# Layer-norm statistics moved one step further ahead, with four-slot rings for the row statistics and the load and loop bounds shifted to match

A Trainium2 kernel in raw Bass, reviewed for correctness before it was run.

## The reference

~~~python
import numpy as np
import jax
import jax.numpy as jnp
def _softmax(x, axis=-1):
    return jax.nn.softmax(x, axis=axis)
def _gelu(x):
    return jax.nn.gelu(x, approximate=True)
def _silu(x):
    return jax.nn.silu(x)
def _sigmoid(x):
    return jax.nn.sigmoid(x)
def _layernorm(x, axis=-1, eps=1e-05):
    m = jnp.mean(x, axis=axis, keepdims=True)
    v = jnp.var(x, axis=axis, keepdims=True)
    return (x - m) / jnp.sqrt(v + eps)
def _scatter_add(tgt, idx, src, axis=0):
    return tgt.at[idx].add(src)
def _segment_sum(src, seg, n):
    return jax.ops.segment_sum(src, seg, n)
kernel_name = 'mk_adj_preln_d1_adj_r2_c2107b'
def setup_inputs(seed: int=0):
    np.random.seed(seed)
    _w = jnp.asarray
    def _rec_inputs():
        import jax
        import jax.numpy as jnp
        _gk = jax.random.key(seed)
        x = -0.0001538 + 1 * jax.random.normal(jax.random.fold_in(_gk, 1), (128, 128, 384), jnp.float32)
        _a = jax.random.bernoulli(jax.random.fold_in(_gk, 2), 0.03125, (128, 128, 128))
        _a = jnp.logical_or(_a, jnp.eye(128, dtype=bool))
        adj = _a
        return (x, adj)
    x, adj = _rec_inputs()
    def _L0_gnn_setup():
        import jax, jax.numpy as jnp
        import numpy as np
        B, S, H = (4, 1024, 384)
        NUM_HEADS = 6
        HEAD_SIZE = H // NUM_HEADS
        NEG = -9000000000000000.0
        def _heads(x):
            b, s, _ = x.shape
            return x.reshape(b, s, NUM_HEADS, HEAD_SIZE).transpose(0, 2, 1, 3)
        key = jax.random.key(seed)
        ks = jax.random.split(key, 10)
        seq_inputs = jax.random.normal(ks[0], (B, S, H), dtype=jnp.float32)
        gm = jax.random.randint(ks[1], (B, S, S), 0, 2) > 0
        graph_mask = gm | jnp.eye(S, dtype=bool)[None]
        sc = 1.0 / np.sqrt(H)
        Wq = jax.random.normal(ks[2], (H, H), dtype=jnp.float32) * sc
        bq = jnp.zeros((H,), dtype=jnp.float32)
        Wk = jax.random.normal(ks[3], (H, H), dtype=jnp.float32) * sc
        bk = jnp.zeros((H,), dtype=jnp.float32)
        Wv = jax.random.normal(ks[4], (H, H), dtype=jnp.float32) * sc
        bv = jnp.zeros((H,), dtype=jnp.float32)
        Wf = jax.random.normal(ks[5], (H, H), dtype=jnp.float32) * sc
        bf = jnp.zeros((H,), dtype=jnp.float32)
        return {'seq_inputs': seq_inputs, 'Wq': Wq, 'bq': bq, 'Wk': Wk, 'bk': bk, 'Wv': Wv, 'bv': bv, 'Wf': Wf, 'bf': bf, 'graph_mask': graph_mask}
    _L0_gnn_all = _L0_gnn_setup()
    _L0_gnn_in = {k: v for k, v in _L0_gnn_all.items() if k in ('Wq', 'bq', 'Wk', 'bk', 'Wv', 'bv', 'Wf', 'bf')}
    del _L0_gnn_all
    return {'x': x, 'adj': adj, 'L0_gnn_Wq': _L0_gnn_in['Wq'], 'L0_gnn_bq': _L0_gnn_in['bq'], 'L0_gnn_Wk': _L0_gnn_in['Wk'], 'L0_gnn_bk': _L0_gnn_in['bk'], 'L0_gnn_Wv': _L0_gnn_in['Wv'], 'L0_gnn_bv': _L0_gnn_in['bv'], 'L0_gnn_Wf': _L0_gnn_in['Wf'], 'L0_gnn_bf': _L0_gnn_in['bf']}
def reference(x, adj, L0_gnn_Wq, L0_gnn_bq, L0_gnn_Wk, L0_gnn_bk, L0_gnn_Wv, L0_gnn_bv, L0_gnn_Wf, L0_gnn_bf):
    import jax
    import jax.numpy as jnp
    def _L0_gnn_ref(seq_inputs, Wq, bq, Wk, bk, Wv, bv, Wf, bf, graph_mask):
        import jax, jax.numpy as jnp
        import numpy as np
        B, S, H = (4, 1024, 384)
        NUM_HEADS = 6
        HEAD_SIZE = H // NUM_HEADS
        NEG = -9000000000000000.0
        def _heads(x):
            b, s, _ = x.shape
            return x.reshape(b, s, NUM_HEADS, HEAD_SIZE).transpose(0, 2, 1, 3)
        q = _heads(seq_inputs @ Wq + bq)
        k = _heads(seq_inputs @ Wk + bk)
        v = _heads(seq_inputs @ Wv + bv)
        scores = jnp.einsum('bhqd,bhkd->bhqk', q, k) / np.sqrt(HEAD_SIZE)
        bias = jnp.where(graph_mask, 0.0, NEG)[:, None]
        probs = jax.nn.softmax(scores + bias, axis=-1)
        ctx = jnp.einsum('bhqk,bhkd->bhqd', probs, v)
        ctx = ctx.transpose(0, 2, 1, 3).reshape(seq_inputs.shape[0], seq_inputs.shape[1], H)
        return ctx @ Wf + bf
    h = jnp.maximum(_layernorm(x, axis=-1), 0.0)
    x = x + _L0_gnn_ref(h, L0_gnn_Wq, L0_gnn_bq, L0_gnn_Wk, L0_gnn_bk, L0_gnn_Wv, L0_gnn_bv, L0_gnn_Wf, L0_gnn_bf, adj)
    return x
_drawn_inputs = setup_inputs
def setup_inputs(seed=0):
    import zlib
    import numpy as np
    out = dict(_drawn_inputs(seed))
    spreads = {'L0_gnn_bq': (0.0, 0.67),
     'L0_gnn_bk': (0.0, 0.8),
     'L0_gnn_bv': (0.0, 0.1),
     'L0_gnn_bf': (0.0, 0.1)}
    factors = {}
    for name, (base, spread) in spreads.items():
        noise = np.random.default_rng([zlib.crc32(name.encode()), seed]).standard_normal(out[name].shape)
        drawn = base * np.exp(spread * noise) if base else spread * noise
        out[name] = jnp.asarray(drawn.astype(out[name].dtype))
    for name, factor in factors.items():
        out[name] = (out[name] * factor).astype(out[name].dtype)
    return out
~~~

## The kernel before

This version passed the check below.

~~~python
from contextlib import ExitStack
import concourse.bass as bass
from concourse import mybir
F32 = mybir.dt.float32
F32R = mybir.dt.float32r
U8 = mybir.dt.uint8
ALU = mybir.AluOpType
ACT = mybir.ActivationFunctionType
P = 128
RING = 8
GROUP = 4
LEAD_N = 9
LEAD_H = 8
LEAD_V = 4
LEAD_X = 4
NORM_EPS = 1e-5
MASKED = 9000000000000000.0
def bass_preln_graph_attention(nc, x, adj, Wq, bq, Wk, bk, Wv, bv, Wf, bf, out):
    B, S, H = x.shape
    C = H // P
    D = 64
    NH = H // D
    HALF = NH // 2
    ROOT = 0.125
    O_RING = 4
    TILES = 2 * C
    SHARE = [[0], [1, 2], [3, 4], [5]]
    assert S == P and H == C * P and C == 3 and D * NH == H and B % RING == 0
    START, FIRST = -LEAD_N, GROUP
    LOOPS = (B - LEAD_N - FIRST) // RING
    SPLIT_W = START + 2
    AFTER, END = FIRST + RING * LOOPS, B + 1
    with ExitStack() as ctx:
        def sb(name, shape, dt=F32):
            return ctx.enter_context(nc.sbuf_tensor(name, shape, dt))
        def psum(name, shape):
            return ctx.enter_context(nc.psum_tensor(name, shape, F32))
        def sem(name):
            return ctx.enter_context(nc.semaphore(name))
        w_raw = sb("w_raw", [P, 4, C, H])
        w_hi = sb("w_hi", [P, 4, C, H], F32R)
        w_lo = sb("w_lo", [P, 4, C, H], F32R)
        bias_qk = sb("bias_qk", [P, TILES])
        bv_rows = sb("bv_rows", [P, H])
        bf_rows = sb("bf_rows", [P, H])
        ident = sb("ident", [P, P])
        minus_half = sb("minus_half", [P, 1])
        x_in = sb("x_in", [P, RING, H])
        x_bf = sb("x_bf", [P, RING, H])
        h_rows = sb("h_rows", [P, 2, H])
        hT_hi = sb("hT_hi", [P, C, RING, P], F32R)
        hT_lo = sb("hT_lo", [P, C, RING, P], F32R)
        qkT = sb("qkT", [P, TILES, 2, GROUP * P])
        v_rows = sb("v_rows", [P, RING, H])
        adj_in = sb("adj_in", [P, 2, GROUP, P], U8)
        mask = sb("mask", [P, 2, P])
        neg_scores = sb("neg_scores", [P, NH, P])
        neg_max = sb("neg_max", [P, NH])
        probs = sb("probs", [P, NH, P])
        row_sum = sb("row_sum", [P, NH])
        inv_sum = sb("inv_sum", [P, NH])
        probs_n = sb("probs_n", [P, NH, P])
        pT = sb("pT", [P, 2, NH, P])
        cT_hi = sb("cT_hi", [P, 2, C, P], F32R)
        cT_lo = sb("cT_lo", [P, 2, C, P], F32R)
        out_rows = sb("out_rows", [P, O_RING, H])
        bn = sb("bn", [P, 2, 6])
        mean_var = sb("mean_var", [P, 2, 2])
        var_eps = sb("var_eps", [P, 2, 1])
        rstd = sb("rstd", [P, 2, 1])
        shift = sb("shift", [P, 2, 1])
        ps_even = psum("ps_even", [P, 512])
        ps_odd = psum("ps_odd", [P, 512])
        ps_pT = psum("ps_pT", [P, 2, 512])
        ps_ctx = psum("ps_ctx", [P, 512])
        ps_hT = psum("ps_hT", [P, 512])
        ps_v = psum("ps_v", [P, 512])
        ps_qk = psum("ps_qk", [P, 512])
        w_loaded = [sem(f"w_loaded{i}") for i in range(4)]
        b_loaded = sem("b_loaded")
        x_loaded = [sem(f"x_loaded{i}") for i in range(RING)]
        adj_loaded = [sem(f"adj_loaded{i}") for i in range(2)]
        out_stored = [sem(f"out_stored{i}") for i in range(O_RING)]
        zeroed = sem("zeroed")
        consts_ready = sem("consts_ready")
        w_hi_ready = sem("w_hi_ready")
        w_lo_ready = sem("w_lo_ready")
        bn_done = sem("bn_done")
        moments = sem("moments")
        var_ready = sem("var_ready")
        rstd_done = sem("rstd_done")
        norm_ready = sem("norm_ready")
        h_ready = sem("h_ready")
        hT_ready = sem("hT_ready")
        hT_hi_ready = sem("hT_hi_ready")
        hT_split = sem("hT_split")
        qk_ready = sem("qk_ready")
        qk_drained = sem("qk_drained")
        v_ready = sem("v_ready")
        v_drained = sem("v_drained")
        x_bf_ready = sem("x_bf_ready")
        mask_ready = sem("mask_ready")
        scores_ready = sem("scores_ready")
        masked = sem("masked")
        exp_done = sem("exp_done")
        inv_ready = sem("inv_ready")
        probs_ready = sem("probs_ready")
        pT_ready = sem("pT_ready")
        pT_drained = sem("pT_drained")
        ctx_ready = sem("ctx_ready")
        cT_hi_ready = sem("cT_hi_ready")
        cT_split = sem("cT_split")
        proj_ready = sem("proj_ready")
        out_ready = sem("out_ready")
        pool_passed, dve_passed = sem("pool_passed"), sem("dve_passed")
        adj_rows = adj
        W_V, W_Q, W_K, W_F = range(4)
        w_dram = [w.rearrange("(c p) n -> p c n", p=P) for w in (Wv, Wq, Wk, Wf)]
        def count(it, s, per=1, plus=0):
            return it * (RING * per) + (s * per + plus)
        def lap(it, s, ring=RING):
            return it * (RING // ring) + (s // ring + 1)
        def wait(eng, semaphore, value):
            if not isinstance(value, int) or value > 0:
                eng.wait_ge(semaphore, value)
        def held(eng, value):
            return value if isinstance(value, int) else eng.snap(value)
        def inside(it, s):
            return not isinstance(it, int) or 0 <= s < B
        def run(eng, step):
            for s in range(START, FIRST):
                step(0, s)
            with eng.Fori(0, LOOPS) as it:
                for s in range(FIRST, FIRST + RING):
                    step(it, s)
            for s in range(AFTER, END):
                step(0, s)
        def group_tiles(it, s):
            g = s // GROUP + 1
            if isinstance(it, int) and not 0 <= g < B // GROUP:
                return []
            return [(t, it * (2 * TILES) + (g * TILES + t)) for t in SHARE[s % GROUP]]
        def out_bank(s):
            return (ps_v, ps_qk)[len(SHARE[s % GROUP]) - 1]
        def tiles_before(it, s, place):
            s -= 1
            while len(SHARE[s % GROUP]) <= place:
                s -= 1
            g = s // GROUP + 1
            return it * (2 * TILES) + (g * TILES + SHARE[s % GROUP][place] + 1)
        block = ctx.enter_context(nc.Block())
        @block.sync
        def _(sp):
            LEAD = 12
            def at(it, s):
                return held(sp, count(it, s))
            def load_x(it, s):
                if inside(it, s):
                    here = at(it, s)
                    wait(sp, x_bf_ready, count(it, s, plus=1 - RING))
                    wait(sp, h_ready, count(it, s, plus=1 - RING))
                    sp.dma_start(x_in[:, s % RING, :], x[bass.ds(here, 1), :, :].rearrange("b p n -> (b p) n")).then_inc(x_loaded[s % RING], 16)
            def load_adj(it, s):
                if inside(it, s) and s % GROUP == 0:
                    here, made = at(it, s), held(sp, count(it, s, plus=-GROUP))
                    if not isinstance(it, int):
                        sp.wait_ge(adj_loaded[s // GROUP % 2], 16)
                    wait(sp, mask_ready, made)
                    sp.dma_start(adj_in[:, s // GROUP % 2, :, :], adj_rows[:, bass.ds(here, GROUP), :]).then_inc(adj_loaded[s // GROUP % 2], 16)
            def store(it, s):
                here = at(it, s)
                wait(sp, out_ready, count(it, s, plus=1))
                sp.dma_start(out[bass.ds(here, 1), :, :].rearrange("b p n -> (b p) n"), out_rows[:, s % O_RING, :]).then_inc(out_stored[s % O_RING], 16)
            for s in range(LEAD):
                load_x(0, s)
                if s < LEAD - GROUP:
                    load_adj(0, s)
            loops = (B - LEAD) // RING
            with sp.Fori(0, loops) as it:
                for s in range(RING):
                    store(it, s)
                    load_x(it, s + LEAD)
                    load_adj(it, s + LEAD - GROUP)
            for s in range(RING * loops, B):
                store(0, s)
                load_x(0, s + LEAD)
                load_adj(0, s + LEAD - GROUP)
            for i in range(O_RING):
                sp.wait_ge(out_stored[i], 16 * (B // O_RING))
        @block.gpsimd
        def _(pool):
            pool.memset(ident[:], 0.0).then_inc(zeroed, 1)
            pool.memset(minus_half[:], -0.5).then_inc(consts_ready, 1)
            pool.wait_ge(zeroed, 1)
            pool.affine_select(out=ident[:], in_=ident[:], compare_op=ALU.not_equal, fill=1.0, base=0,
                               pattern=[[-1, P]], channel_multiplier=1).then_inc(consts_ready, 1)
            pool.wait_ge(consts_ready, 2)
            def norm_factors(it, s):
                if not inside(it, s):
                    return
                r = s % 2
                wait(pool, h_ready, count(it, s, plus=-1))
                wait(pool, var_ready, count(it, s, plus=1))
                pool.tensor_tensor(rstd[:, r, :], var_eps[:, r, :], minus_half[:], ALU.pow).then_inc(rstd_done, 1)
                wait(pool, rstd_done, count(it, s, plus=1))
                pool.sem_inc(pool_passed)
                pool.tensor_scalar(shift[:, r, :], mean_var[:, r, 0:1], rstd[:, r, :], -1.0, ALU.mult, ALU.mult).then_inc(norm_ready, 1)
            def make_mask(it, s):
                if not inside(it, s):
                    return
                wait(pool, masked, count(it, s - 2, NH, NH))
                wait(pool, adj_loaded[s // GROUP % 2], lap(it, s) * 16)
                pool.sem_inc(pool_passed)
                pool.tensor_scalar(mask[:, s % 2, :], adj_in[:, s // GROUP % 2, s % GROUP, :], -1.0,
                                   MASKED / ROOT, ALU.add, ALU.mult).then_inc(mask_ready, 1)
            def add_bf(it, s):
                if not inside(it, s):
                    return
                if isinstance(it, int) and s == 0:
                    pool.wait_ge(b_loaded, 64)
                wait(pool, out_ready, count(it, s, plus=1 - RING))
                wait(pool, x_loaded[s % RING], lap(it, s) * 16)
                pool.tensor_tensor(x_bf[:, s % RING, :], x_in[:, s % RING, :], bf_rows[:], ALU.add).then_inc(x_bf_ready, 1)
            def normalise(it, s):
                if not inside(it, s):
                    return
                wait(pool, pT_ready, count(it, s))
                wait(pool, inv_ready, count(it, s, plus=1))
                pool.sem_inc(pool_passed)
                for h in range(NH):
                    last = pool.tensor_scalar(probs_n[:, h, :], probs[:, h, :], inv_sum[:, h:h + 1], 1.0,
                                              ALU.mult, ALU.mult)
                last.then_inc(probs_ready, 1)
            def step(it, s):
                norm_factors(it, s + LEAD_N)
                make_mask(it, s + 1)
                add_bf(it, s + LEAD_X)
                normalise(it, s)
            run(pool, step)
        @block.scalar
        def _(act):
            act.dma_start(w_raw[:, W_V, :, :], w_dram[W_V]).then_inc(w_loaded[W_V], 16)
            act.dma_start(w_raw[:, W_Q, :, :], w_dram[W_Q]).then_inc(w_loaded[W_Q], 16)
            with nc.allow_non_contiguous_dma("biases, a column for each chunk of features"):
                act.dma_start(bias_qk[:, 0:C], bq.rearrange("(c p) -> p c", p=P)).then_inc(b_loaded, 16)
                act.dma_start(bias_qk[:, C:TILES], bk.rearrange("(c p) -> p c", p=P)).then_inc(b_loaded, 16)
            act.dma_start(bv_rows[:], bv.rearrange("(a n) -> a n", a=1).broadcast_to([P, H])).then_inc(b_loaded, 16)
            act.dma_start(bf_rows[:], bf.rearrange("(a n) -> a n", a=1).broadcast_to([P, H])).then_inc(b_loaded, 16)
            act.dma_start(w_raw[:, W_K, :, :], w_dram[W_K]).then_inc(w_loaded[W_K], 16)
            act.dma_start(w_raw[:, W_F, :, :], w_dram[W_F]).then_inc(w_loaded[W_F], 16)
            def layer_norm(it, s):
                if not inside(it, s):
                    return
                wait(act, hT_ready, count(it, s, plus=-1))
                wait(act, x_loaded[s % RING], lap(it, s) * 16)
                wait(act, norm_ready, count(it, s, plus=1))
                act.activation(h_rows[:, s % 2, :], x_in[:, s % RING, :], ACT.Relu,
                               bias=shift[:, s % 2, :], scale=rstd[:, s % 2, :]).then_inc(h_ready, 1)
            def exps(it, s):
                if not inside(it, s):
                    return
                wait(act, probs_ready, count(it, s))
                for h in range(NH):
                    wait(act, masked, count(it, s, NH, h + 1))
                    last = act.activation(probs[:, h, :], neg_scores[:, h, :], ACT.Exp,
                                          bias=neg_max[:, h:h + 1], scale=-1.0, accum_out=row_sum[:, h:h + 1])
                last.then_inc(exp_done, 1)
            def hT_to_hi(it, s):
                if not inside(it, s):
                    return
                wait(act, hT_ready, count(it, s, plus=1))
                act.activation(hT_hi[:, :, s % RING, :], ps_hT[:, 0:H].rearrange("p (c n) -> p c n", c=C),
                               ACT.Copy).then_inc(hT_hi_ready, 1)
            def drain_qk(it, s):
                for place, (t, number) in enumerate(group_tiles(it, s)):
                    if isinstance(it, int) and number == 0:
                        act.wait_ge(b_loaded, 64)
                    wait(act, qk_ready, number + 1)
                    act.activation(qkT[:, t, (s // GROUP + 1) % 2, :], (ps_qk, ps_v)[place][:, :], ACT.Identity,
                                   bias=bias_qk[:, t:t + 1]).then_inc(qk_drained, 1)
            def drain_pT(it, s):
                if not inside(it, s):
                    return
                wait(act, pT_ready, count(it, s, plus=1))
                act.activation(pT[:, s % 2, :, :].rearrange("p (b h) n -> p b (h n)", b=2), ps_pT[:, :, 0:HALF * P],
                               ACT.Copy).then_inc(pT_drained, 1)
            def step(it, s):
                exps(it, s)
                layer_norm(it, s + LEAD_N)
                drain_qk(it, s)
                hT_to_hi(it, s + LEAD_H)
                drain_pT(it, s)
                if isinstance(it, int) and s - SPLIT_W in range(4):
                    i = s - SPLIT_W
                    act.wait_ge(w_loaded[i], 16)
                    act.activation(w_hi[:, i, :, :], w_raw[:, i, :, :], ACT.Copy).then_inc(w_hi_ready, 1)
            run(act, step)
        @block.tensor
        def _(pe):
            pe.wait_ge(consts_ready, 2)
            def three_passes(o, hi, lo, w_hi_part, w_lo_part, stationary_w=False):
                n = 0
                for c in range(C):
                    for a, w in ((hi, w_hi_part), (hi, w_lo_part), (lo, w_hi_part)):
                        lhsT, rhs = (w(c), a(c)) if stationary_w else (a(c), w(c))
                        last = pe.matmul(o, lhsT, rhs, start=(n == 0), stop=(n == 3 * C - 1))
                        n += 1
                return last
            def scores(it, s):
                if not inside(it, s):
                    return
                g = s // GROUP
                if s % GROUP == 0:
                    wait(pe, qk_drained, it * (2 * TILES) + (g + 1) * TILES)
                wait(pe, masked, count(it, s, NH))
                j = (s % GROUP) * P
                for h in range(NH):
                    rows = slice(D * (h % 2), D * (h % 2) + D)
                    bank = (ps_even, ps_odd)[h % 2]
                    last = pe.matmul(bank[:, (h // 2) * P:(h // 2 + 1) * P],
                                     qkT[rows, h // 2, g % 2, j:j + P], qkT[rows, C + h // 2, g % 2, j:j + P],
                                     start=True, stop=True)
                last.then_inc(scores_ready, 1)
            def context(it, s):
                if not inside(it, s):
                    return
                wait(pe, v_drained, count(it, s, plus=1))
                wait(pe, cT_split, count(it, s))
                wait(pe, pT_drained, count(it, s, plus=1))
                for h in range(NH):
                    o = D * (h % 2)
                    last = pe.matmul(ps_ctx[o:o + D, (h // 2) * P:(h // 2 + 1) * P],
                                     v_rows[:, s % RING, h * D:(h + 1) * D], pT[:, s % 2, h, :],
                                     start=True, stop=True)
                last.then_inc(ctx_ready, 1)
            def transpose_h(it, s):
                if not inside(it, s):
                    return
                wait(pe, hT_split, count(it, s))
                wait(pe, h_ready, count(it, s, plus=1))
                for c in range(C):
                    last = pe.transpose(ps_hT[:, c * P:(c + 1) * P], h_rows[:, s % 2, c * P:(c + 1) * P], ident[:])
                last.then_inc(hT_ready, 1)
            def project_v(it, s):
                if not inside(it, s):
                    return
                step_s = s - LEAD_V
                if isinstance(it, int) and s == 0:
                    pe.wait_ge(w_lo_ready, W_V + 1)
                wait(pe, v_drained, count(it, s))
                wait(pe, out_ready, count(it, step_s - 1))
                wait(pe, qk_drained, tiles_before(it, step_s, 1))
                wait(pe, hT_split, count(it, s, plus=1))
                r = s % RING
                three_passes(ps_v[:, 0:H], lambda c: hT_hi[:, c, r, :], lambda c: hT_lo[:, c, r, :],
                             lambda c: w_hi[:, W_V, c, :], lambda c: w_lo[:, W_V, c, :]).then_inc(v_ready, 1)
            def project_qk(it, s):
                g = s // GROUP + 1
                slots = slice(g % 2 * GROUP, g % 2 * GROUP + GROUP)
                for place, (t, number) in enumerate(group_tiles(it, s)):
                    if t == 0:
                        wait(pe, hT_split, count(it, g * GROUP, plus=GROUP))
                    if place:
                        wait(pe, v_drained, count(it, s + LEAD_V, plus=1))
                    else:
                        wait(pe, qk_drained, tiles_before(it, s, 0))
                    i, m = (W_Q, W_K)[t // C], t % C
                    if isinstance(it, int) and g == 0:
                        pe.wait_ge(w_lo_ready, i + 1)
                    cols = slice(m * P, (m + 1) * P)
                    three_passes(ps_qk[:, :] if place == 0 else ps_v[:, :],
                                 lambda c: hT_hi[:, c, slots, :], lambda c: hT_lo[:, c, slots, :],
                                 lambda c: w_hi[:, i, c, cols], lambda c: w_lo[:, i, c, cols],
                                 stationary_w=True).then_inc(qk_ready, 1)
            def project_out(it, s):
                if not inside(it, s):
                    return
                if isinstance(it, int) and s == 0:
                    pe.wait_ge(w_lo_ready, W_F + 1)
                tiles = group_tiles(it, s + 1)
                if len(tiles) == 2:
                    wait(pe, qk_drained, tiles[0][1] + 1)
                elif inside(it, s + 1 + LEAD_V):
                    wait(pe, v_drained, count(it, s + 1 + LEAD_V, plus=1))
                wait(pe, out_ready, count(it, s))
                wait(pe, cT_split, count(it, s, plus=1))
                r = s % 2
                three_passes(out_bank(s + 1)[:, 0:H], lambda c: cT_hi[:, r, c, :], lambda c: cT_lo[:, r, c, :],
                             lambda c: w_hi[:, W_F, c, :], lambda c: w_lo[:, W_F, c, :]).then_inc(proj_ready, 1)
            def transpose_probs(it, s):
                if not inside(it, s):
                    return
                wait(pe, pT_drained, count(it, s))
                wait(pe, probs_ready, count(it, s, plus=1))
                for h in range(NH):
                    c = (h % HALF) * P
                    last = pe.transpose(ps_pT[:, h // HALF, c:c + P], probs_n[:, h, :], ident[:])
                last.then_inc(pT_ready, 1)
            def step(it, s):
                scores(it, s)
                context(it, s - 1)
                project_v(it, s + LEAD_V)
                project_qk(it, s)
                project_out(it, s - 1)
                transpose_h(it, s + LEAD_H)
                transpose_probs(it, s)
            run(pe, step)
        @block.vector
        def _(dve):
            def row_moments(it, s):
                if not inside(it, s):
                    return
                r = s % 2
                wait(dve, norm_ready, count(it, s, plus=-1))
                wait(dve, x_loaded[s % RING], lap(it, s) * 16)
                dve.bn_stats(bn[:, r, :], x_in[:, s % RING, :]).then_inc(bn_done, 1)
                wait(dve, bn_done, count(it, s, plus=1))
                dve.sem_inc(dve_passed)
                dve.bn_aggr(mean_var[:, r, :], bn[:, r, :]).then_inc(moments, 1)
                wait(dve, moments, count(it, s, plus=1))
                dve.tensor_scalar(var_eps[:, r, :], mean_var[:, r, 1:2], NORM_EPS, None, ALU.add).then_inc(var_ready, 1)
            def mask_and_max(it, s):
                if not inside(it, s):
                    return
                wait(dve, mask_ready, count(it, s, plus=1))
                wait(dve, scores_ready, count(it, s, plus=1))
                dve.sem_inc(dve_passed)
                for h in range(NH):
                    bank = (ps_even, ps_odd)[h % 2]
                    dve.tensor_tensor_reduce(neg_scores[:, h, :], bank[:, (h // 2) * P:(h // 2 + 1) * P],
                                             mask[:, s % 2, :], -ROOT, 3.0e38, ALU.add, ALU.min,
                                             neg_max[:, h:h + 1]).then_inc(masked, 1)
            def split_context(it, s):
                if not inside(it, s):
                    return
                r = s % 2
                wait(dve, ctx_ready, count(it, s, plus=1))
                dve.tensor_copy(cT_hi[:, r, :, :].rearrange("p c n -> p (c n)"), ps_ctx[:, 0:H]).then_inc(cT_hi_ready, 1)
                wait(dve, cT_hi_ready, count(it, s, plus=1))
                dve.tensor_tensor(cT_lo[:, r, :, :].rearrange("p c n -> p (c n)"), ps_ctx[:, 0:H],
                                  cT_hi[:, r, :, :].bitcast(F32).rearrange("p c n -> p (c n)"),
                                  ALU.subtract).then_inc(cT_split, 1)
            def invert_sums(it, s):
                if not inside(it, s):
                    return
                wait(dve, exp_done, count(it, s, plus=1))
                dve.reciprocal(inv_sum[:], row_sum[:]).then_inc(inv_ready, 1)
            def hT_to_lo(it, s):
                if not inside(it, s):
                    return
                wait(dve, hT_hi_ready, count(it, s, plus=1))
                dve.tensor_tensor(hT_lo[:, :, s % RING, :], ps_hT[:, 0:H].rearrange("p (c n) -> p c n", c=C),
                                  hT_hi[:, :, s % RING, :].bitcast(F32), ALU.subtract).then_inc(hT_split, 1)
            def drain_v(it, s):
                if not inside(it, s):
                    return
                if isinstance(it, int) and s == 0:
                    dve.wait_ge(b_loaded, 64)
                wait(dve, v_ready, count(it, s, plus=1))
                dve.tensor_tensor(v_rows[:, s % RING, :], ps_v[:, 0:H], bv_rows[:], ALU.add).then_inc(v_drained, 1)
            def residual(it, s):
                if not inside(it, s):
                    return
                wait(dve, x_bf_ready, count(it, s, plus=1))
                wait(dve, out_stored[s % O_RING], (lap(it, s, O_RING) - 1) * 16)
                wait(dve, proj_ready, count(it, s, plus=1))
                dve.tensor_tensor(out_rows[:, s % O_RING, :], out_bank(s + 1)[:, 0:H], x_bf[:, s % RING, :],
                                  ALU.add).then_inc(out_ready, 1)
            def step(it, s):
                row_moments(it, s + LEAD_N)
                mask_and_max(it, s)
                split_context(it, s - 1)
                drain_v(it, s + LEAD_V)
                invert_sums(it, s)
                residual(it, s - 1)
                hT_to_lo(it, s + LEAD_H)
                if isinstance(it, int) and s - SPLIT_W in range(4):
                    i = s - SPLIT_W
                    dve.wait_ge(w_hi_ready, i + 1)
                    dve.tensor_tensor(w_lo[:, i, :, :], w_raw[:, i, :, :], w_hi[:, i, :, :].bitcast(F32),
                                      ALU.subtract).then_inc(w_lo_ready, 1)
            run(dve, step)
_INS = ["x", "adj", "L0_gnn_Wq", "L0_gnn_bq", "L0_gnn_Wk", "L0_gnn_bk", "L0_gnn_Wv", "L0_gnn_bv", "L0_gnn_Wf", "L0_gnn_bf"]
def kernel(**inputs):
    import numpy as _np
    import concourse.bacc as _bacc
    from concourse import mybir as _mybir
    from concourse.bass_utils import run_bass_kernel_spmd as _run
    nc = _bacc.Bacc("TRN2", target_bir_lowering=False, num_devices=1)
    arrays, args = {}, []
    for name in _INS:
        a = _np.asarray(inputs[name])
        if name == "adj":
            a = a.transpose(1, 0, 2)
        a = _np.ascontiguousarray(a)
        arrays[f"in_{name}_dram"] = a
        args.append(nc.dram_tensor(f"in_{name}_dram", a.shape, _mybir.dt.from_np(a.dtype), kind="ExternalInput").ap())
    shape = inputs["x"].shape
    args.append(nc.dram_tensor("out_0_dram", shape, _mybir.dt.from_np(_np.dtype("float32")), kind="ExternalOutput").ap())
    bass_preln_graph_attention(nc, *args)
    r = _run(nc, [arrays], core_ids=[0])
    return r.results[0]["out_0_dram"]
~~~

## The change

The change takes the layer-norm statistics off the critical path. Row moments on the Vector engine and the inverse deviation and shift on GpSimd now run ten steps ahead (`LEAD_M`), one step before the ScalarE normalisation that uses them, and come late in each step, behind the attention work. The small statistics buffers grow from two slots to four, so that their reuse waits are looser. The prologue start and load lead of the sync queue move by the same one step.

~~~diff
--- before.py
+++ after.py
@@ -8,8 +8,9 @@
 ACT = mybir.ActivationFunctionType
 P = 128
 RING = 8
 GROUP = 4
+LEAD_M = 10
 LEAD_N = 9
 LEAD_H = 8
 LEAD_V = 4
 LEAD_X = 4
@@ -22,14 +23,15 @@
     NH = H // D
     HALF = NH // 2
     ROOT = 0.125
     O_RING = 4
+    N_RING = 4
     TILES = 2 * C
     SHARE = [[0], [1, 2], [3, 4], [5]]
     assert S == P and H == C * P and C == 3 and D * NH == H and B % RING == 0
-    START, FIRST = -LEAD_N, GROUP
-    LOOPS = (B - LEAD_N - FIRST) // RING
-    SPLIT_W = START + 2
+    START, FIRST = -LEAD_M, GROUP
+    LOOPS = (B - LEAD_M - FIRST) // RING
+    SPLIT_W = START + 3
     AFTER, END = FIRST + RING * LOOPS, B + 1
     with ExitStack() as ctx:
         def sb(name, shape, dt=F32):
             return ctx.enter_context(nc.sbuf_tensor(name, shape, dt))
@@ -63,13 +65,13 @@
         pT = sb("pT", [P, 2, NH, P])
         cT_hi = sb("cT_hi", [P, 2, C, P], F32R)
         cT_lo = sb("cT_lo", [P, 2, C, P], F32R)
         out_rows = sb("out_rows", [P, O_RING, H])
-        bn = sb("bn", [P, 2, 6])
-        mean_var = sb("mean_var", [P, 2, 2])
-        var_eps = sb("var_eps", [P, 2, 1])
-        rstd = sb("rstd", [P, 2, 1])
-        shift = sb("shift", [P, 2, 1])
+        bn = sb("bn", [P, N_RING, 6])
+        mean_var = sb("mean_var", [P, N_RING, 2])
+        var_eps = sb("var_eps", [P, N_RING, 1])
+        rstd = sb("rstd", [P, N_RING, 1])
+        shift = sb("shift", [P, N_RING, 1])
         ps_even = psum("ps_even", [P, 512])
         ps_odd = psum("ps_odd", [P, 512])
         ps_pT = psum("ps_pT", [P, 2, 512])
         ps_ctx = psum("ps_ctx", [P, 512])
@@ -150,9 +152,9 @@
             return it * (2 * TILES) + (g * TILES + SHARE[s % GROUP][place] + 1)
         block = ctx.enter_context(nc.Block())
         @block.sync
         def _(sp):
-            LEAD = 12
+            LEAD = 13
             def at(it, s):
                 return held(sp, count(it, s))
             def load_x(it, s):
                 if inside(it, s):
@@ -197,10 +199,10 @@
             pool.wait_ge(consts_ready, 2)
             def norm_factors(it, s):
                 if not inside(it, s):
                     return
-                r = s % 2
-                wait(pool, h_ready, count(it, s, plus=-1))
+                r = s % N_RING
+                wait(pool, h_ready, count(it, s, plus=1 - N_RING))
                 wait(pool, var_ready, count(it, s, plus=1))
                 pool.tensor_tensor(rstd[:, r, :], var_eps[:, r, :], minus_half[:], ALU.pow).then_inc(rstd_done, 1)
                 wait(pool, rstd_done, count(it, s, plus=1))
                 pool.sem_inc(pool_passed)
@@ -231,12 +233,12 @@
                     last = pool.tensor_scalar(probs_n[:, h, :], probs[:, h, :], inv_sum[:, h:h + 1], 1.0,
                                               ALU.mult, ALU.mult)
                 last.then_inc(probs_ready, 1)
             def step(it, s):
-                norm_factors(it, s + LEAD_N)
                 make_mask(it, s + 1)
                 add_bf(it, s + LEAD_X)
                 normalise(it, s)
+                norm_factors(it, s + LEAD_M)
             run(pool, step)
         @block.scalar
         def _(act):
             act.dma_start(w_raw[:, W_V, :, :], w_dram[W_V]).then_inc(w_loaded[W_V], 16)
@@ -254,9 +256,9 @@
                 wait(act, hT_ready, count(it, s, plus=-1))
                 wait(act, x_loaded[s % RING], lap(it, s) * 16)
                 wait(act, norm_ready, count(it, s, plus=1))
                 act.activation(h_rows[:, s % 2, :], x_in[:, s % RING, :], ACT.Relu,
-                               bias=shift[:, s % 2, :], scale=rstd[:, s % 2, :]).then_inc(h_ready, 1)
+                               bias=shift[:, s % N_RING, :], scale=rstd[:, s % N_RING, :]).then_inc(h_ready, 1)
             def exps(it, s):
                 if not inside(it, s):
                     return
                 wait(act, probs_ready, count(it, s))
@@ -409,10 +411,10 @@
         def _(dve):
             def row_moments(it, s):
                 if not inside(it, s):
                     return
-                r = s % 2
-                wait(dve, norm_ready, count(it, s, plus=-1))
+                r = s % N_RING
+                wait(dve, norm_ready, count(it, s, plus=1 - N_RING))
                 wait(dve, x_loaded[s % RING], lap(it, s) * 16)
                 dve.bn_stats(bn[:, r, :], x_in[:, s % RING, :]).then_inc(bn_done, 1)
                 wait(dve, bn_done, count(it, s, plus=1))
                 dve.sem_inc(dve_passed)
@@ -466,14 +468,14 @@
                 wait(dve, proj_ready, count(it, s, plus=1))
                 dve.tensor_tensor(out_rows[:, s % O_RING, :], out_bank(s + 1)[:, 0:H], x_bf[:, s % RING, :],
                                   ALU.add).then_inc(out_ready, 1)
             def step(it, s):
-                row_moments(it, s + LEAD_N)
                 mask_and_max(it, s)
                 split_context(it, s - 1)
                 drain_v(it, s + LEAD_V)
                 invert_sums(it, s)
                 residual(it, s - 1)
+                row_moments(it, s + LEAD_M)
                 hT_to_lo(it, s + LEAD_H)
                 if isinstance(it, int) and s - SPLIT_W in range(4):
                     i = s - SPLIT_W
                     dve.wait_ge(w_hi_ready, i + 1)
~~~

## The check

The check is the build for the chip, then a run in the instruction-level simulator with its race detector on. The run must end, and the outputs must be finite and agree with the reference within bounds. The ways it can end:

A. it passes
B. a data race: two accesses to the same memory (SBUF, PSUM or DRAM) that nothing orders, a PSUM bank conflict among them
C. a semaphore race: a wait that different increments can meet, or an increment or clear that is not ordered with a wait and can change what the wait sees
D. deadlock or hang: instructions wait on each other for ever, whether the build finds the cycle, the simulator stops, or the run times out
E. NaN or inf turns up in an output or on the way
F. wrong values: finite, but they differ from the reference by more than the check allows
G. a read of memory that was never written or still holds another tile's data, or an access out of bounds
H. the build refuses the kernel: no space, an operand or instruction that the hardware rules do not allow, or a check of the builder such as low-precision accumulation
I. the chip stops the program with an error

## The review, before the run

**Trip bounds.** B is 128. `START` is -10, `LOOPS` is (128-10-4)//8 = 14 and `AFTER` is 116. Inside `Fori` the largest index is 11+104+10 = 125, so the unguarded `inside` is safe. `SPLIT_W` stays at -7, so the weight split keeps its place. All five engines cover 0..127 once.

**Statistics rings.** `bn`, `mean_var` and `var_eps` slot `s % N_RING` is rewritten after `wait(dve, norm_ready, count(it, s, plus=1 - N_RING))`. That means `norm_factors(s-4)` is complete, and with it every reader of the slot. `rstd` and `shift` are rewritten after `h_ready` reaches s-3, so `layer_norm(s-4)` has finished reading. RING is a multiple of 4, so the slot index holds inside the loop. Safe.

**x_in.** `load_x(s)` waits for `x_bf_ready` and `h_ready` of s-8. `h_ready` also implies the moments of s-8 were taken. No overwrite.

**PSUM.** The bank hand-overs between `ps_v` and `ps_qk` keep their waits; only the place of `row_moments` within the Vector step has moved. Numerics and shapes are unchanged.

**Sync queue prologue: the place of least trust.** `LEAD` goes from 12 to 13, and the prologue is:

`for s in range(LEAD): load_x(0, s); if s < LEAD - GROUP: load_adj(0, s)`

Before, `s < 8` loaded adjacency groups 0 and 4 only, and group 8 came in the loop after `load_x(12)`. Now `s < 9` admits s = 8, and 8 % GROUP is 0. So `load_adj(0, 8)` is issued right after `load_x(0, 8)` and ahead of `load_x(0, 9)` to `load_x(0, 12)`. It reuses slot 0 of `adj_in`, so it executes `wait(sp, mask_ready, made)` with made = 8-4 = 4.

`mask_ready` reaches 4 only after `make_mask(3)`, which GpSimd runs in step 2 (`make_mask(it, s + 1)`). To get there GpSimd must pass `norm_factors(9)` at the end of step -1. That waits for `var_ready` >= 10, which `row_moments(9)` gives in Vector step -1.

`row_moments(9)` waits for `x_loaded[1]` >= lap(0, 9)*16 = 32. Only `load_x(1)` has added 16. The other 16 come from `load_x(9)`, which stands behind the blocked `load_adj(8)` in the SP program.

The cycle is:
- SP waits for `mask_ready` >= 4.
- GpSimd has made only mask 0 and waits for `var_ready` >= 10.
- Vector waits for `x_loaded[1]` >= 32.
- The increment sits later in SP's own program.

The queues run in program order, and apart from `load_x(1)` no instruction ahead of the blocked `load_adj(8)` or on another queue increments `x_loaded[1]`. Moving `norm_factors` behind `make_mask` lets one mask through, not four.

In the old order `load_x(8)` to `load_x(12)` were all issued before the wait for four masks. `make_mask(3)` in step 2 needed x only up to 11, so it ran.

**Does anything fail earlier?** Steps -10 to -2 need x 0..8 only. `load_x(8)` needs `x_bf_ready` >= 1 (GpSimd step -4) and `h_ready` >= 1 (ScalarE step -9), both reachable. Weights and biases arrive on the ScalarE queue and do not depend on SP. The rings are ordered, so no race precedes the stall. SBUF grows by only a few dozen bytes per partition, so the build has room.

**Steady loop.** `load_adj(s + 9)` fires at s = 3 and s = 7, after `load_x(s + 13)`. Group 12 waits for 8 masks, made in GpSimd step 6. That needs moments up to 15, and `load_x(15)` is issued at s = 2. The loop would run; the prologue does not let it start.

Chances: A 3%, B 1%, C 1%, D 93%, E 0.5%, F 0.5%, G 0.5%, H 0.5%, I 0%.

Forecast: D

## The result

The version deadlocked.

~~~text
DeadlockException: Deadlock detected!
simulate(): machine quiescent with 19 timeline(s) still parked — deadlock:
  core 0 I-1834: parked on SemWait { wait: SyncWait { sync_type: semaphore, id: 131, ant_name: Some("hT_split"), wait_mode: sem_ge_imm, wait_value: Some(8), wait_reg: None }, receive_overhead_ns: 12 }
  core 0 I-3513: parked on SemWait { wait: SyncWait { sync_type: semaphore, id: 106, ant_name: Some("x_loaded1"), wait_mode: sem_ge_imm, wait_value: Some(32), wait_reg: None }, receive_overhead_ns: 7 }
  core 0 I-3515: parked on DeviceAcquire { device: Engine { engine: DVE, component: WAIT_STAGE }, role: OTHER, parts: DeviceParts { mask: 65535, mode: 0 } }
  core 0 I-362: parked on SemWait { wait: SyncWait { sync_type: semaphore, id: 125, ant_name: Some("var_ready"), wait_mode: sem_ge_imm, wait_value: Some(10), wait_reg: None }, receive_overhead_ns: 35 }
  core 0 I-364: parked on DeviceAcquire { device: Engine { engine: Pool, component: WAIT_STAGE }, role: OTHER, parts: DeviceParts { mask: 65535, mode: 0 } }
  core 0 I-66: parked on SemWait { wait: SyncWait { sync_type: semaphore, id: 137, ant_name: Some("mask_ready"), wait_mode: sem_ge_imm, wait_value: Some(4), wait_reg: None }, receive_overhead_ns: 0 }
  core 0 I-973: parked on DeviceAcquire { device: Engine { engine: Activation, component: WAIT_STAGE }, role: OTHER, parts: DeviceParts { mask: 65535, mode: 0 } }
  core 0 I-973: parked on SemWait { wait: SyncWait { sync_type: semaphore, id: 139, ant_name: Some("masked"), wait_mode: sem_ge_imm, wait_value: Some(1), wait_reg: None }, receive_overhead_ns: 8 }
  core 0 I-975: parked on DeviceAcquire { device: Engine { engine: Activation, component: WAIT_STAGE }, role: OTHER, parts: DeviceParts { mask: 65535, mode: 0 } }
  core 0 I-977: parked on DeviceAcquire { device: Engine { engine: Activation, component: WAIT_STAGE }, role: OTHER, parts: DeviceParts { mask: 65535, mode: 0 } }
  core 0 I-979: parked on DeviceAcquire { device: Engine { engine: Activation, component: WAIT_STAGE }, role: OTHER, parts: DeviceParts { mask: 65535, mode: 0 } }
  core 0 I-981: parked on DeviceAcquire { device: Engine { engine: Activation, component: WAIT_STAGE }, role: OTHER, parts: DeviceParts { mask: 65535, mode: 0 } }
  core 0 I-983: parked on DeviceAcquire { device: Engine { engine: Activation, component: WAIT_STAGE }, role: OTHER, parts: DeviceParts { mask: 65535, mode: 0 } }
  core 0 I-986: parked on DeviceAcquire { device: Engine { engine: Activation, component: WAIT_STAGE }, role: OTHER, parts: DeviceParts { mask: 65535, mode: 0 } }
[cut]
~~~

## The repair

A later version passed the same check. Against the failing version:

~~~diff
--- before.py
+++ after.py
@@ -154,6 +154,7 @@
         @block.sync
         def _(sp):
             LEAD = 13
+            LEAD_ADJ = 2 * GROUP
             def at(it, s):
                 return held(sp, count(it, s))
             def load_x(it, s):
@@ -175,18 +176,18 @@
                 sp.dma_start(out[bass.ds(here, 1), :, :].rearrange("b p n -> (b p) n"), out_rows[:, s % O_RING, :]).then_inc(out_stored[s % O_RING], 16)
             for s in range(LEAD):
                 load_x(0, s)
-                if s < LEAD - GROUP:
+                if s < LEAD_ADJ:
                     load_adj(0, s)
             loops = (B - LEAD) // RING
             with sp.Fori(0, loops) as it:
                 for s in range(RING):
                     store(it, s)
                     load_x(it, s + LEAD)
-                    load_adj(it, s + LEAD - GROUP)
+                    load_adj(it, s + LEAD_ADJ)
             for s in range(RING * loops, B):
                 store(0, s)
                 load_x(0, s + LEAD)
-                load_adj(0, s + LEAD - GROUP)
+                load_adj(0, s + LEAD_ADJ)
             for i in range(O_RING):
                 sp.wait_ge(out_stored[i], 16 * (B // O_RING))
         @block.gpsimd
~~~

## Which parts matter

Each of these was run through the same check:

- only the part of the repair at lines 157 to 157 (from `def at(it, s):`) of the failing version: deadlocked, as before
- the repair without its part at lines 178 to 178 (from `if s < LEAD - GROUP:`) of the failing version: deadlocked, as before
- the repair without its part at lines 185 to 185 (from `load_adj(it, s + LEAD - GROUP)`) of the failing version: deadlocked, as before
- the repair without its part at lines 189 to 189 (from `load_adj(0, s + LEAD - GROUP)`) of the failing version: deadlocked, as before

## Why

The fault is in the sync queue's prologue. The change raised `LEAD` from 12 to 13. The adjacency lead was written as `LEAD - GROUP`, so it rose from 8 to 9 with it. `if s < LEAD - GROUP:` now admits s = 8, a group start.

In SP's code order the prologue now runs `load_x(0, 8)`, then `load_adj(0, 8)`, then `load_x(0, 9)` to `load_x(0, 12)`. `load_adj(0, 8)` reuses slot 0 of `adj_in`. It therefore waits for `mask_ready` >= 8 - 4 = 4.

Placing the others in code order:

- **GpSimd, step -1:** `make_mask(0)`, `add_bf(3)`, then `norm_factors(9)`, which waits for `var_ready` >= 10. `make_mask(3)`, which brings `mask_ready` to 4, stands in step 2, behind that wait. Only one mask has been made.
- **Vector, step -1:** `drain_v(3)`, then `row_moments(9)`, then `hT_to_lo(7)`. `row_moments(9)` waits for `x_loaded[1]` >= lap(0, 9)*16 = 32. `load_x(1)` has given 16.
- **SP:** the other 16 come from `load_x(9)`, which stands after the waiting `load_adj(8)`.

So SP waits for GpSimd, GpSimd for Vector, and Vector for a later instruction of SP. The tool shows all three waits: `mask_ready` 4, `x_loaded1` 32 and `var_ready` 10.

The other two named waits follow from the Vector stall. `hT_to_lo(7)` is behind `row_moments(9)`, so `hT_split` stops at 7, and `project_qk` in TensorE step 0 waits for 4 + 4 = 8. `mask_and_max(0)` is never reached, so `exps(0)` on ScalarE waits for `masked` >= 1.

The repair sets `LEAD_ADJ = 2 * GROUP`, which is 8, the two groups that `adj_in` holds. It uses this in all three places. The prologue then loads groups 0 and 4 without blocking. Group 8 follows `store(0)` and `load_x(13)` in the loop. `make_mask(3)` needs moments only up to 11, and x up to 12 is issued by then. This cures the cycle, since the order of issue itself changes. `LEAD = 13` and the statistics rings stay and pass.

The runs of parts show that every use must change together. The definition alone is used by no line, so the program is the same. Leaving the prologue condition keeps the cycle above.

The other two runs report a deadlock without a message, so their mechanism is only counted from the code:

- **Loop left at 9, prologue cut to 8:** group 8 is never loaded. `make_mask(8)` waits for `adj_loaded[0]` >= 32 with 16 there.
- **Tail left at 9:** the loop, 14 trips, ends with group 116, and the tail's only group is 124 at s = 115. Group 120 is lost. `make_mask(120)` waits for 256 with 240 there.

The evidence does not settle whether offset 9 would work with `load_adj(8)` issued after all the prologue's `load_x` calls. By the counts it should; not run.

## On a chip

By the code, a chip would hang as well: the increment that Vector needs comes from a DMA that stands behind SP's own unsatisfied wait. The Trainium skill's page "DMA: Bandwidth & Descriptors" says that a DMA's semaphore wait happens on the issuing sequencer before dispatch, so `load_x(9)` would not overtake it. No chip run is shown.

## The review in hindsight

The review was right in both letter and cause. The deciding step was to evaluate `LEAD - GROUP` with the new number, see that "8 % GROUP is 0", and then put `load_adj(0, 8)` in SP's program order ahead of `load_x(0, 9)`. Following `mask_ready` >= 4 back through `var_ready` >= 10 to `x_loaded[1]` >= 32 gave three of the waits that the tool printed, with the same values.

It also asked how many masks the new order of GpSimd's step lets through, and counted one against four. That closed the obvious escape.

The review's claim that the steady loop would run was worked out only for group 12, and no run shown tests it, since every version that kept an offset of 9 anywhere deadlocked. It did not carry the forecast.

## What to carry to other kernels

When a lead or prefetch distance is changed, evaluate every expression derived from it. A distance bounded by a ring's size, as `adj_in`'s two groups are here, should be stated in terms of that ring and not of another buffer's lead.

In a prologue, take each wait on an issuing queue and ask whether anything needed to satisfy it is issued later on that same queue.

If a prologue, a loop and a tail share one distance, change all three together: here each one left behind deadlocked.
